# A change to a kernel

A Trainium2 kernel in raw Bass. Each change is traced through the code before it is run; then its result is given, and at the end why.

## The inputs

From the reference program:

~~~python
kernel_name = 'mk_seq_postln_d1_jaxref_r4_f06ab0'
_drawn_inputs = setup_inputs
def setup_inputs(seed: int=0):
    np.random.seed(seed)
    _w = jnp.asarray
    def _L0_attn_setup():
        import jax, jax.numpy as jnp
        import numpy as np
        D_MODEL = 256
        D_STATE = 128
        BATCH = 16
        SEQ = 512
        LN_EPS = 1e-05
        key = jax.random.key(seed)
        ks = jax.random.split(key, 4)
        x = jax.random.normal(ks[0], (BATCH, SEQ, D_MODEL), dtype=jnp.float32)
        A = jax.random.normal(ks[1], (D_STATE, D_STATE), dtype=jnp.float32) * 0.01
        B = jax.random.normal(ks[2], (D_STATE, D_MODEL), dtype=jnp.float32) * 0.01
        C = jax.random.normal(ks[3], (D_MODEL, D_STATE), dtype=jnp.float32) * 0.01
        D = jnp.ones((D_MODEL,), dtype=jnp.float32)
        gamma = jnp.ones((D_MODEL,), dtype=jnp.float32)
        beta = jnp.zeros((D_MODEL,), dtype=jnp.float32)
        return {'x': x, 'A': A, 'B': B, 'C': C, 'D': D, 'gamma': gamma, 'beta': beta}
    _L0_attn_in = _L0_attn_setup()
    def _L0_ffn_setup():
        import jax, jax.numpy as jnp
        import numpy as np
        B, S, H = (2, 1024, 256)
        I = 128
        E = 8
        TOPK = 2
        NGROUP = 2
        TOPK_GROUP = 1
        ROUTED_SCALE = 1.0
        def _silu(x):
            return x * jax.nn.sigmoid(x)
        key = jax.random.key(seed)
        ks = jax.random.split(key, 9)
        def w(k, shape, s=0.05):
            return jax.random.normal(k, shape, dtype=jnp.float32) * s
        return {'hidden_states': jax.random.normal(ks[0], (B, S, H), dtype=jnp.float32), 'router_weight': w(ks[1], (E, H)), 'correction_bias': w(ks[2], (E,)), 'w_gate': w(ks[3], (E, H, I)), 'w_up': w(ks[4], (E, H, I)), 'w_down': w(ks[5], (E, I, H)), 'sw_gate': w(ks[6], (H, I)), 'sw_up': w(ks[7], (H, I)), 'sw_down': w(ks[8], (I, H))}
    _L0_ffn_in = _L0_ffn_setup()
    _d = {'L0_attn_x': _L0_attn_in['x'], 'L0_attn_A': _L0_attn_in['A'], 'L0_attn_B': _L0_attn_in['B'], 'L0_attn_C': _L0_attn_in['C'], 'L0_attn_D': _L0_attn_in['D'], 'L0_attn_gamma': _L0_attn_in['gamma'], 'L0_attn_beta': _L0_attn_in['beta'], 'L0_ffn_router_weight': _L0_ffn_in['router_weight'], 'L0_ffn_correction_bias': _L0_ffn_in['correction_bias'], 'L0_ffn_w_gate': _L0_ffn_in['w_gate'], 'L0_ffn_w_up': _L0_ffn_in['w_up'], 'L0_ffn_w_down': _L0_ffn_in['w_down'], 'L0_ffn_sw_gate': _L0_ffn_in['sw_gate'], 'L0_ffn_sw_up': _L0_ffn_in['sw_up'], 'L0_ffn_sw_down': _L0_ffn_in['sw_down']}
    _x0 = _d['L0_attn_x']
    _d['L0_attn_x'] = jax.random.normal(jax.random.fold_in(jax.random.key(seed), 1), (2, 2048, 256), dtype=_x0.dtype)
    del _x0
    return _d
def setup_inputs(seed=0):
    import zlib
    import numpy as np
    out = dict(_drawn_inputs(seed))
    spreads = {'L0_attn_D': (1.0, 0.2), 'L0_attn_gamma': (1.0, 0.2), 'L0_attn_beta': (0.0, 0.1)}
    factors = {'L0_attn_A': 8.0, 'L0_attn_B': 6.224, 'L0_attn_C': 5.965}
    for name, (base, spread) in spreads.items():
        noise = np.random.default_rng([zlib.crc32(name.encode()), seed]).standard_normal(out[name].shape)
        drawn = base * np.exp(spread * noise) if base else spread * noise
        out[name] = jnp.asarray(drawn.astype(out[name].dtype))
    for name, factor in factors.items():
        out[name] = (out[name] * factor).astype(out[name].dtype)
    return out
~~~

## The kernel

This version passes the check below. Parts that the changes do not touch are left out, as marked.

~~~python
from contextlib import ExitStack
import concourse.bass as bass
from concourse import mybir
ALU = mybir.AluOpType
ACT = mybir.ActivationFunctionType
F32 = mybir.dt.float32
F16 = mybir.dt.float16
I32 = mybir.dt.int32
AX_X = mybir.AxisListType.X
RMAX = bass.bass_isa.ReduceOp.max
P = 128
LN_EPS = 1e-5
MET = 2.0 ** -20
def ssm_moe_kernel(nc, x, A, B, C, D, gamma, beta, router_weight, correction_bias,
                   w_gate, w_up, w_down, sw_gate, sw_up, sw_down, out):
    NB, S, DM = x.shape
    NS = A.shape[0]
    E, _, I = w_gate.shape
    KT = DM // P
    L = NB * S // P
    NCH = P // NB
    WARM = 4
    T4 = 4
    G = L // T4
    GT = T4 * P
    E1 = E + 1
    EPG = E // 2
    assert NS == P and I == P and DM == 2 * P and L % (2 * T4) == 0
    XS = 2.0 ** 11
    WTOP = 14
    CS = 2.0 ** 14
    with ExitStack() as ctx:
        def sb(name, shape, dt=F32):
            return ctx.enter_context(nc.sbuf_tensor(name, shape, dt))
        def sem(name):
            return ctx.enter_context(nc.semaphore(name))
# ... lines 37 to 52 left out
        AT = sb("AT", [P, NS])
        BT = sb("BT", [P, KT, NS])
        CT = sb("CT", [P, KT, P])
# ... lines 56 to 61 left out
        wg = sb("wg", [P, E1, KT, I])
        wu = sb("wu", [P, E1, KT, I])
        wd = sb("wd", [P, E1, DM])
        wg16 = sb("wg16", [P, 2, E1, KT, I], F16)
        wu16 = sb("wu16", [P, 2, E1, KT, I], F16)
        wmax = sb("wmax", [P, 4])
        wmax_all = sb("wmax_all", [P, 4])
        wpow = sb("wpow", [P, 4])
        wscale = sb("wscale", [P, 4])
        g_un = sb("g_un", [P, 1])
        u_un = sb("u_un", [P, 2])
        l_un = sb("l_un", [P, 1])
        late = xT[:, :, :, :].rearrange("p k l c -> p (k l c)")
        y1 = late[:, 0:T4 * DM].rearrange("p (t d) -> p t d", t=T4)
        x2 = late[:, T4 * DM:3 * T4 * DM].rearrange("p (a t d) -> p a t d", a=2, t=T4)
        sg, gu, h = (late[:, 3 * T4 * DM + i * 2 * GT:3 * T4 * DM + (i + 1) * 2 * GT].rearrange("p (b t) -> p b t", b=2)
# ... lines 78 to 90 left out
        top, second, other, mask = (sb(n, [P, T4, 2]) for n in ("top", "second", "other", "mask"))
        pick1, pick2, peak = sb("pick1", [P, T4, E]), sb("pick2", [P, T4, E]), sb("peak", [P, T4, 2])
        countdown = sb("countdown", [P, T4, E])
        comb = sb("comb", [P, T4, 2, E], F16)
        combT = sb("combT", [2 * E, GT], F16)
        pick = sb("pick", [2 * E, E, P], F16)
        bank = [ctx.enter_context(nc.psum_tensor(f"bank{i}", [P, 512], F32)) for i in range(8)]
        ps_scan = bank[0:2]
        ps_xT = bank[2:6]
        ps_g, ps_u, ps_y = bank[0:2], bank[2:4], bank[4:6]
# ... lines 101 to 110 left out
        runs_done = sem("runs_done")
        skip_done, res_done = sem("skip_done"), sem("res_done")
        wmax_part, wmax_known, wstep, weights_ready = sem("wmax_part"), sem("wmax_known"), sem("wstep"), sem("weights_ready")
        rwT_ready, rw_ready = sem("rwT_ready"), sem("rw_ready")
        gstates_ready, c_done, y1_done = sem("gstates_ready"), sem("c_done"), sem("y1_done")
        st1_done, mv1_done, scaled1, z1_done = sem("st1_done"), sem("mv1_done"), sem("scaled1"), sem("z1_done")
        st2_done, mv2_done, x2_ready = sem("st2_done"), sem("mv2_done"), sem("x2_ready")
        rstd_step, rstd1_ready, rstd2_ready, rstd3_ready = sem("rstd_step"), sem("rstd1_ready"), sem("rstd2_ready"), sem("rstd3_ready")
        x2_turned, x2_high, x2_low = sem("x2_turned"), sem("x2_high"), sem("x2_low")
        logits_done, th_done, route_step = sem("logits_done"), sem("th_done"), sem("route_step")
        comb_turned, combT_ready = sem("comb_turned"), sem("combT_ready")
        up_done, silu_done, gu_done, cb_done, h_done, down_done = (
            sem("up_done"), sem("silu_done"), sem("gu_done"), sem("cb_done"), sem("h_done"), sem("down_done"))
        z2_done, st3_done, mv3_done, out_ready, out_sent = (
            sem("z2_done"), sem("st3_done"), sem("mv3_done"), sem("out_ready"), sem("out_sent"))
        x_dram = x.rearrange("b s d -> (b s) d").rearrange("(p l) d -> p l d", l=L)
# ... lines 127 to 129 left out
        ROUTED = [(w_gate, wg), (w_up, wu)]
        SHARED = [(sw_gate, wg), (sw_up, wu)]
        NMAT, NVEC, NW = 4, 4, 6
        STEPS = 27
        block = ctx.enter_context(nc.Block())
        @block.sync
        def _(sp):
            for n, c in enumerate(chunks):
                sp.dma_start(xres[:, c * T4:(c + 1) * T4, :], x_dram[:, c * T4:(c + 1) * T4, :]).then_inc(x_in[c], 16)
                if n == 0:
                    sp.dma_start(A_sb[:, :], A).then_inc(mats_in, 16)
                    sp.dma_start(B_sb[:, :], B).then_inc(mats_in, 16)
                    sp.dma_start(C_sb[:, :, :], C.rearrange("(k p) n -> p k n", p=P)).then_inc(mats_in, 16)
                    sp.dma_start(rw_sb[:, :], router_weight).then_inc(mats_in, 16)
            sp.dma_start(D_bc[:, :], D.partition_broadcast(P)).then_inc(vecs_in, 16)
            sp.dma_start(gamma_bc[:, :], gamma.partition_broadcast(P)).then_inc(vecs_in, 16)
            sp.dma_start(beta_bc[:, :], beta.partition_broadcast(P)).then_inc(vecs_in, 16)
            sp.dma_start(cbias_bc[:, :], correction_bias.partition_broadcast(P)).then_inc(vecs_in, 16)
            for dram, tile in ROUTED:
                sp.dma_start(tile[:, 1:E1, :, :].rearrange("p e k i -> p (e k) i"),
                             dram.rearrange("e (k p) i -> p (e k) i", p=P)).then_inc(w_in, 16)
            for dram, tile in SHARED:
                sp.dma_start(tile[:, 0, :, :], dram.rearrange("(k p) i -> p k i", p=P)).then_inc(w_in, 16)
            sp.dma_start(wd[:, 1:E1, :], w_down.rearrange("e i d -> i e d")).then_inc(w_in, 16)
            sp.dma_start(wd[:, 0, :], sw_down).then_inc(w_in, 16)
            def send(g):
                sp.wait_ge(out_ready, (g + 1) * T4)
                sp.dma_start(out_dram[:, bass.ds(g * T4, T4), :], xskip[:, bass.ds(g * T4, T4), :]).then_inc(out_sent, 16)
            with sp.Fori(0, G) as g:
                send(g)
            sp.wait_ge(out_sent, 16 * G)
        @block.tensor
        def _(pe):
# ... lines 163 to 183 left out
            def scan_step(s, tile, before):
                for k in range(KT):
                    pe.matmul(ps_scan[s % 2][:, 0:P], BT[:, k, :], xT[:, k, tile, :], start=(k == 0), stop=False)
                if s:
                    pe.wait_ge(scan_tanh, s)
                pe.matmul(ps_scan[s % 2][:, 0:P], AT[:, :], before, start=False, stop=True).then_inc(scan_mm, 1)
# ... lines 190 to 226 left out
            def piece(e, g, par):
                if e in (0, 1):
                    if e == 0:
                        if not isinstance(g, int) or g:
                            pe.wait_ge(combT_ready, g)
                    else:
                        pe.wait_ge(y1_done, g * 2 + 1)
                    pe.wait_ge(gstates_ready, g + 1)
                    for j in range(2):
                        last = pe.matmul(ps_misc[:, j * DM:(j + 1) * DM], gstates[:, 2 * e + j, :],
                                         CT[:, :, :].rearrange("p k d -> p (k d)"), start=True, stop=True)
                        last.then_inc(c_done, 1)
                elif e in (5, 6):
                    half = e - 5
                    if half == 0:
                        pe.wait_ge(x2_ready, (g + 1) * T4)
                    else:
                        pe.wait_ge(x2_low, g * 2 + 1)
                    for k in range(KT):
                        for j in range(2):
                            last = pe.transpose(ps_misc[:, (k * 2 + j) * P:(k * 2 + j + 1) * P],
                                                x2[:, par, 2 * half + j, k * P:(k + 1) * P], ident[:, :])
                    last.then_inc(x2_turned, 1)
            def logits(g, par):
                pe.wait_ge(x2_low, g * 2 + 2)
                for t in range(T4):
                    n = 0
                    for px, pw in ((0, 0), (0, 1), (1, 0)):
                        for k in range(KT):
                            last = pe.matmul(ps_misc[:, t * E:(t + 1) * E], x2T[:, par, px, k, t * P:(t + 1) * P],
                                             rw16[:, pw, k, :], start=(n == 0), stop=(n == 3 * KT - 1))
                            n += 1
                last.then_inc(logits_done, 1)
            def turn_comb(g):
                pe.wait_ge(route_step, (g + 1) * STEPS)
                for t in range(T4):
                    last = pe.transpose(ps_misc16[0:2 * E, t * P:(t + 1) * P],
                                        comb[:, t, :, :].rearrange("p a e -> p (a e)"), ident16[:, :])
                last.then_inc(comb_turned, 1)
            def up(g, e, par, b):
                n = g * E1 + e
                if not isinstance(n, int) or n >= 2:
                    pe.wait_ge(gu_done, n - 1)
                if e == 0:
                    pe.wait_ge(x2_low, g * 2 + 2)
                for ps, w in ((ps_g[b], wg16), (ps_u[b], wu16)):
                    m = 0
                    for k in range(KT):
                        for pw, px in ((0, 0), (0, 1), (1, 0)):
                            last = pe.matmul(ps[:, :], w[:, pw, e, k, :], x2T[:, par, px, k, :],
                                             start=(m == 0), stop=(m == 3 * KT - 1))
                            m += 1
                last.then_inc(up_done, 1)
            def spread_comb(g, e):
                if e == 1:
                    pe.wait_ge(combT_ready, g + 1)
                pe.matmul(ps_comb[:, :], pick[:, e - 1, :], combT[:, :], start=True, stop=True).then_inc(cb_done, 1)
            def down(g, e, b):
                if e == 0:
                    pe.wait_ge(gu_done, g * E1 + 1)
                else:
                    pe.wait_ge(h_done, g * E + e)
                if e == 0 and (not isinstance(g, int) or g):
                    pe.wait_ge(z2_done, 2 * g)
                for t in range(T4):
                    last = pe.matmul(ps_y[t // 2][:, (t % 2) * DM:(t % 2 + 1) * DM], h[:, b, t * P:(t + 1) * P],
                                     wd[:, e, :], start=(e == 0 and t % 2 == 0), stop=(e == E1 - 1),
                                     skip_group_check=True)
                last.then_inc(down_done, 1)
            def group(g, par, final=False):
                for e in range(E1):
                    b = (par + e) % 2
                    if e:
                        spread_comb(g, e)
                    if e < E1 - 1:
                        up(g, e + 1, par, 1 - b)
                    elif not final:
                        up(g + 1, 0, 1 - par, 1 - b)
                    if e == 0:
                        turn_comb(g)
                    down(g, e, b)
                    if not final:
                        piece(e, g + 1, 1 - par)
                        if e == 7:
                            logits(g + 1, 1 - par)
            pe.sem_inc(runs_done, 1)
            pe.wait_ge(weights_ready, 1)
            for e in range(E1):
                piece(e, 0, 0)
            logits(0, 0)
            up(0, 0, 0, 0)
            group(0, 0)
            group(1, 1)
            with pe.Fori(1, G // 2 - 1) as two:
                group(two * 2, 0)
                group(two * 2 + 1, 1)
            group(G - 2, 0)
            group(G - 1, 1, final=True)
        @block.scalar
        def _(act):
            s = 0
            for tile in range(L - WARM, L):
                act.wait_ge(scan_mm, s + 1)
                if tile < L - 1:
                    nc.scalar.activation(run_state[:, s % 2, :], ps_scan[s % 2][:, 0:P], ACT.Tanh).then_inc(scan_tanh, 1)
# ... lines 332 to 336 left out
            for tile in range(L):
                act.wait_ge(scan_mm, s + 1)
                if tile < L - 1:
                    nc.scalar.activation(run_state[:, s % 2, :], ps_scan[s % 2][:, 0:P], ACT.Tanh).then_inc(scan_tanh, 1)
# ... lines 341 to 345 left out
            for tile in range(L):
                act.wait_ge(scan_mm, s + 1)
                nc.scalar.activation(states[:, tile, :], ps_scan[s % 2][:, 0:P], ACT.Tanh).then_inc(scan_tanh, 1)
                s += 1
            act.wait_ge(met_known, 1)
            runs_met = act.value_load(met[0:1, 0:1], min_val=0, max_val=1)
            with act.If(runs_met == 0):
                act.sem_inc(fb_tanh, 1)
                with act.Fori(0, NCH) as c:
                    with act.Fori(0, L // 2) as l:
                        for j in range(2):
                            act.wait_ge(fb_mm, c * L + l * 2 + (j + 1))
                            nc.scalar.activation(states[:, l * 2 + j, :].rearrange("p (b c) -> p c b", b=NB)[:, c, :],
                                                 ps_scan[j][:, 0:NB], ACT.Tanh).then_inc(fb_kept, 1)
                            nc.scalar.activation(fb_state[:, j, :], ps_scan[j][:, 0:NB], ACT.Tanh).then_inc(fb_tanh, 1)
            def piece(e, g, par):
                if e in (6, 7):
                    half = e - 6
                    act.wait_ge(x2_turned, g * 2 + half + 1)
                    nc.scalar.activation(
                        x2T[:, par, 0, :, half * 2 * P:(half + 1) * 2 * P],
                        ps_misc[:, :].rearrange("p (k t) -> p k t", k=KT), ACT.Copy, scale=XS).then_inc(x2_high, 1)
                elif e == 8:
                    act.wait_ge(logits_done, g + 1)
                    if not isinstance(g, int) or g:
                        act.wait_ge(route_step, g * STEPS)
                    nc.scalar.activation(th[:, :, :], ps_misc[:, 0:T4 * E].rearrange("p (t e) -> p t e", t=T4),
                                         ACT.Tanh, scale=l_un[:, 0:1]).then_inc(th_done, 1)
            def silu(g, e, b):
                n = g * E1 + e
                act.wait_ge(up_done, n + 1)
                if not isinstance(n, int) or n >= 2:
                    act.wait_ge(gu_done, n - 1)
                nc.scalar.activation(sg[:, b, :], ps_g[b][:, :], ACT.Silu, scale=g_un[:, 0:1]).then_inc(silu_done, 1)
            def group(g, par, final=False):
                for e in range(E1):
                    silu(g, e, (par + e) % 2)
                    if e == 0:
                        act.wait_ge(comb_turned, g + 1)
                        if not isinstance(g, int) or g:
                            act.wait_ge(cb_done, g * E)
                        nc.scalar.activation(combT[:, :], ps_misc16[0:2 * E, 0:GT], ACT.Copy).then_inc(combT_ready, 1)
                    if not final:
                        piece(e, g + 1, 1 - par)
            act.wait_ge(weights_ready, 1)
            for e in range(E1):
                piece(e, 0, 0)
# ... lines 393 to 400 left out
        def _(dve):
# ... lines 402 to 413 left out
            dve.wait_ge(vecs_in, 16 * NVEC)
            nc.vector.tensor_scalar(D_bc[:, :], D_bc[:, :], 1.0, None, ALU.add).then_inc(wstep, 1)
            dve.wait_ge(wstep, 1)
            for c in range(L // T4):
                dve.wait_ge(x_in[c], 16)
                nc.vector.tensor_tensor(xskip[:, c * T4:(c + 1) * T4, :], xres[:, c * T4:(c + 1) * T4, :],
                                        D_bc[:, :].unsqueeze(1).to_broadcast([P, T4, DM]), ALU.mult).then_inc(skip_done, 1)
            dve.wait_ge(w_in, 16 * NW)
            nc.vector.memset(wmax[:, :], 0.0).then_inc(wstep, 1)
            dve.wait_ge(wstep, 2)
            for i, w in enumerate((wg, wu)):
                nc.vector.tensor_reduce(wmax[:, i:i + 1], w[:, :, :, :].rearrange("p e k i -> p (e k i)"), AX_X, ALU.max,
                                        apply_absolute_value=True).then_inc(wmax_part, 1)
            dve.wait_ge(rwT_ready, 1)
            nc.vector.tensor_reduce(wmax[:, 2:3], rwT[:, :, :].rearrange("p k e -> p (k e)"), AX_X, ALU.max,
                                    apply_absolute_value=True).then_inc(wmax_part, 1)
            dve.wait_ge(wmax_known, 1)
            nc.vector.tensor_scalar(wpow[:, :], wmax_all[:, :], 2.0 ** -60, None, ALU.max).then_inc(wstep, 1)
            dve.wait_ge(wstep, 3)
            nc.vector.tensor_scalar(wpow[:, :].bitcast(I32), wpow[:, :].bitcast(I32), 0x7F800000, None,
                                    ALU.bitwise_and).then_inc(wstep, 1)
            dve.wait_ge(wstep, 4)
            nc.vector.tensor_scalar(wscale[:, :].bitcast(I32), wpow[:, :].bitcast(I32), -1.0,
                                    float((2 * 127 + WTOP) << 23), ALU.mult, ALU.add).then_inc(wstep, 1)
            UN = 2.0 ** -WTOP / XS
            nc.vector.tensor_scalar(g_un[:, :], wpow[:, 0:1], UN, None, ALU.mult).then_inc(wstep, 1)
            nc.vector.tensor_scalar(u_un[:, 0:1], wpow[:, 1:2], UN, None, ALU.mult).then_inc(wstep, 1)
            nc.vector.tensor_scalar(u_un[:, 1:2], wpow[:, 1:2], UN / CS, None, ALU.mult).then_inc(wstep, 1)
            nc.vector.tensor_scalar(l_un[:, :], wpow[:, 2:3], 0.5 * UN, None, ALU.mult).then_inc(wstep, 1)
            dve.wait_ge(wstep, 9)
            step = 9
            for i, (w, w16) in enumerate(((wg, wg16), (wu, wu16))):
                flat = w[:, :, :, :].rearrange("p e k i -> p (e k i)")
                high, low = (w16[:, a, :, :, :].rearrange("p e k i -> p (e k i)") for a in range(2))
                nc.vector.tensor_scalar(high, flat, wscale[:, i:i + 1], None, ALU.mult).then_inc(wstep, 1)
                step += 1
                dve.wait_ge(wstep, step)
                nc.vector.scalar_tensor_tensor(low, flat, wscale[:, i:i + 1], high, ALU.mult, ALU.subtract).then_inc(wstep, 1)
                step += 1
            flat = rwT[:, :, :].rearrange("p k e -> p (k e)")
            high, low = (rw16[:, a, :, :].rearrange("p k e -> p (k e)") for a in range(2))
            nc.vector.tensor_scalar(high, flat, wscale[:, 2:3], None, ALU.mult).then_inc(wstep, 1)
            step += 1
            dve.wait_ge(wstep, step)
            nc.vector.scalar_tensor_tensor(low, flat, wscale[:, 2:3], high, ALU.mult, ALU.subtract).then_inc(weights_ready, 1)
            dve.wait_ge(scan_tanh, WARM + 2 * L)
            nc.vector.tensor_tensor(met_diff[:, :, :],
                                    states[:, L - 1, :].rearrange("p (b c) -> p b c", b=NB)[:, :, 0:NCH - 1],
                                    seed[:, :, 1:NCH], ALU.subtract).then_inc(met_step, 1)
            dve.wait_ge(met_step, 1)
            nc.vector.tensor_reduce(met_row[:, 0:1], met_diff[:, :, :].rearrange("p b c -> p (b c)"), AX_X, ALU.max,
                                    apply_absolute_value=True).then_inc(met_part, 1)
            dve.wait_ge(met_all, 1)
            nc.vector.tensor_scalar(met[:, :], met_row[:, 1:2], MET, None, ALU.is_le).then_inc(met_known, 1)
            def stats(k, g, src, ready, st_sem, mv_sem, t0, t1):
                for t in range(t0, t1):
                    nc.vector.bn_stats(st[:, k, t, :], src(t)).then_inc(st_sem, 1)
                dve.wait_ge(st_sem, g * T4 + t1)
                nc.vector.memset(carrier[:, :], 0.0)
                for t in range(t0, t1):
                    nc.vector.bn_aggr(mv[:, k, t, :], st[:, k, t, :]).then_inc(mv_sem, 1)
            def piece(e, g, par):
                if e in (1, 2):
                    e -= 1
                    dve.wait_ge(c_done, g * T4 + 2 * (e + 1))
                    nc.vector.tensor_tensor(y1[:, 2 * e:2 * e + 2, :], ps_misc[:, :].rearrange("p (j d) -> p j d", j=2),
                                            xskip[:, bass.ds(g * T4 + 2 * e, 2), :], ALU.add).then_inc(y1_done, 1)
                    dve.wait_ge(y1_done, g * 2 + (e + 1))
                    stats(0, g, lambda t: y1[:, t, :], None, st1_done, mv1_done, 2 * e, 2 * e + 2)
                elif e == 3:
                    dve.wait_ge(mv1_done, (g + 1) * T4)
                    for t in range(T4):
                        nc.vector.scalar_tensor_tensor(y1[:, t, :], y1[:, t, :], mv[:, 0, t, 0:1], gamma_bc[:, :],
                                                       ALU.subtract, ALU.mult).then_inc(scaled1, 1)
                    dve.wait_ge(rstd1_ready, g + 1)
                    for t in range(T4):
                        dve.wait_ge(scaled1, g * T4 + (t + 1))
                        nc.vector.scalar_tensor_tensor(y1[:, t, :], y1[:, t, :], rstd[:, 0, 1, t:t + 1],
                                                       xres[:, g * T4 + t, :], ALU.mult, ALU.add).then_inc(z1_done, 1)
                elif e == 4:
                    dve.wait_ge(z1_done, (g + 1) * T4)
                    stats(1, g, lambda t: y1[:, t, :], None, st2_done, mv2_done, 0, T4)
                elif e == 5:
                    dve.wait_ge(rstd2_ready, g + 1)
                    dve.wait_ge(mv2_done, (g + 1) * T4)
                    for t in range(T4):
                        nc.vector.tensor_scalar(x2[:, par, t, :], y1[:, t, :], mv[:, 1, t, 0:1],
                                                rstd[:, 1, 1, t:t + 1], ALU.subtract, ALU.mult).then_inc(x2_ready, 1)
                elif e in (6, 7):
                    half = e - 6
                    dve.wait_ge(x2_high, g * 2 + half + 1)
                    nc.vector.scalar_tensor_tensor(
                        x2T[:, par, 1, :, half * 2 * P:(half + 1) * 2 * P],
                        ps_misc[:, :].rearrange("p (k t) -> p k t", k=KT), XS,
                        x2T[:, par, 0, :, half * 2 * P:(half + 1) * 2 * P], ALU.mult, ALU.subtract).then_inc(x2_low, 1)
            def route(g):
                done = 0
                tt, ts = nc.vector.tensor_tensor, nc.vector.tensor_scalar
                def then(ins):
                    nonlocal done
                    done += 1
                    ins.then_inc(route_step, 1)
                    dve.wait_ge(route_step, g * STEPS + done)
                def over_experts(v):
                    return v.to_broadcast([P, T4, E])
                def first_greatest(onehot, v):
                    then(nc.vector.tensor_reduce(peak[:, :, 0], v, AX_X, ALU.max))
                    then(tt(onehot, v, over_experts(peak[:, :, 0:1]), ALU.is_equal))
                    then(tt(onehot, onehot, countdown[:, :, :], ALU.mult))
                    then(nc.vector.tensor_reduce(peak[:, :, 0], onehot, AX_X, ALU.max))
                    then(tt(onehot, onehot, over_experts(peak[:, :, 0:1]), ALU.is_equal))
                dve.wait_ge(th_done, g + 1)
                then(ts(score[:, :, :], th[:, :, :], 0.5, 0.5, ALU.mult, ALU.add))
                then(tt(choice[:, :, :], score[:, :, :], cbias_bc[:, :].unsqueeze(1).to_broadcast([P, T4, E]), ALU.add))
                by2 = choice[:, :, :].rearrange("p t (q a) -> p t q a", a=2)
                tt(more[:, :, :], by2[:, :, :, 0], by2[:, :, :, 1], ALU.max)
                then(tt(less[:, :, :], by2[:, :, :, 0], by2[:, :, :, 1], ALU.min))
                more2 = more[:, :, :].rearrange("p t (q a) -> p t q a", a=2)
                less2 = less[:, :, :].rearrange("p t (q a) -> p t q a", a=2)
                tt(top[:, :, :], more2[:, :, :, 0], more2[:, :, :, 1], ALU.max)
                tt(second[:, :, :], more2[:, :, :, 0], more2[:, :, :, 1], ALU.min)
                then(tt(other[:, :, :], less2[:, :, :, 0], less2[:, :, :, 1], ALU.max))
                then(tt(second[:, :, :], second[:, :, :], other[:, :, :], ALU.max))
                then(tt(top[:, :, :], top[:, :, :], second[:, :, :], ALU.add))
                tt(mask[:, :, 0:1], top[:, :, 0:1], top[:, :, 1:2], ALU.is_ge)
                then(tt(mask[:, :, 1:2], top[:, :, 0:1], top[:, :, 1:2], ALU.is_lt))
                by_group = choice[:, :, :].rearrange("p t (q a) -> p t q a", q=2)
                then(tt(by_group, by_group, mask[:, :, :].unsqueeze(3).to_broadcast([P, T4, 2, EPG]), ALU.mult))
                first_greatest(pick1[:, :, :], choice[:, :, :])
                then(nc.vector.scalar_tensor_tensor(choice[:, :, :], pick1[:, :, :], -1e30, choice[:, :, :], ALU.mult, ALU.add))
                first_greatest(pick2[:, :, :], choice[:, :, :])
                then(tt(pick1[:, :, :], pick1[:, :, :], pick2[:, :, :], ALU.add))
                then(tt(pick1[:, :, :], pick1[:, :, :], score[:, :, :], ALU.mult))
                then(nc.vector.tensor_reduce(peak[:, :, 0], pick1[:, :, :], AX_X, ALU.add))
                then(ts(peak[:, :, 1], peak[:, :, 0], 1e-20, 1.0 / CS, ALU.add, ALU.mult))
                then(nc.vector.reciprocal(peak[:, :, 0], peak[:, :, 1]))
                then(tt(pick1[:, :, :], pick1[:, :, :], over_experts(peak[:, :, 0:1]), ALU.mult))
                if not isinstance(g, int) or g:
                    dve.wait_ge(comb_turned, g)
                then(nc.vector.tensor_copy(comb[:, :, 0, :], pick1[:, :, :]))
                then(tt(comb[:, :, 1, :], pick1[:, :, :], comb[:, :, 0, :], ALU.subtract))
                assert done == STEPS, done
            def inner(g, e, b):
                n = g * E1 + e
                dve.wait_ge(silu_done, n + 1)
                if not isinstance(n, int) or n >= 2:
                    dve.wait_ge(down_done, n - 1)
                if e == 0:
                    nc.vector.scalar_tensor_tensor(h[:, b, :], ps_u[b][:, :], u_un[:, 0:1], sg[:, b, :],
                                                   ALU.mult, ALU.mult).then_inc(gu_done, 1)
                else:
                    nc.vector.scalar_tensor_tensor(gu[:, b, :], ps_u[b][:, :], u_un[:, 1:2], sg[:, b, :],
                                                   ALU.mult, ALU.mult).then_inc(gu_done, 1)
                    dve.wait_ge(gu_done, n + 1)
                    dve.wait_ge(cb_done, g * E + e)
                    nc.vector.tensor_tensor(h[:, b, :], ps_comb[:, :], gu[:, b, :], ALU.mult).then_inc(h_done, 1)
            def close(step, g, par):
                if step == 0:
                    dve.wait_ge(down_done, (g + 1) * E1)
                    for j in range(2):
                        part = x2[:, par, 2 * j:2 * j + 2, :]
                        nc.vector.tensor_tensor(part, ps_y[j][:, :].rearrange("p (j d) -> p j d", j=2), part,
                                                ALU.add).then_inc(z2_done, 1)
                    dve.wait_ge(z2_done, (g + 1) * 2)
                    stats(2, g, lambda t: x2[:, par, t, :], None, st3_done, mv3_done, 0, T4)
                else:
                    dve.wait_ge(rstd3_ready, g + 1)
                    dve.wait_ge(mv3_done, (g + 1) * T4)
                    for t in range(T4):
                        nc.vector.tensor_scalar(xskip[:, g * T4 + t, :], x2[:, par, t, :], mv[:, 2, t, 0:1],
                                                rstd[:, 2, 1, t:t + 1], ALU.subtract, ALU.mult).then_inc(out_ready, 1)
            def group(g, par, first=False, final=False):
                for e in range(E1):
                    inner(g, e, (par + e) % 2)
                    if e in (0, 1) and not first:
                        close(e, g - 1, 1 - par)
                    if not final:
                        piece(e, g + 1, 1 - par)
                        if e == E1 - 1:
                            route(g + 1)
            dve.wait_ge(res_done, L // T4)
            dve.wait_ge(skip_done, L // T4)
            for e in range(E1):
                piece(e, 0, 0)
# ... lines 598 to 604 left out
            group(G - 1, 1, final=True)
            close(0, G - 1, 1)
            close(1, G - 1, 1)
        @block.gpsimd
        def _(pool):
            nc.gpsimd.memset(ident[:, :], 0.0).then_inc(const_step, 1)
            pool.wait_ge(const_step, 1)
            nc.gpsimd.affine_select(out=ident[:, :], in_=ident[:, :], compare_op=ALU.not_equal, fill=1.0, base=0,
                                    pattern=[[-1, P]], channel_multiplier=1).then_inc(consts, 1)
            pool.wait_ge(consts, 1)
            nc.gpsimd.tensor_copy(ident16[:, :], ident[:, :]).then_inc(consts, 1)
            nc.gpsimd.memset(pick[:, :, :], 0.0).then_inc(const_step, 1)
            pool.wait_ge(const_step, 2)
            for a in range(2):
                nc.gpsimd.affine_select(out=pick[:, :, :], in_=pick[:, :, :], compare_op=ALU.not_equal, fill=1.0,
                                        base=-a * E, pattern=[[-1, E], [0, P]], channel_multiplier=1).then_inc(const_step, 1)
                pool.wait_ge(const_step, 3 + a)
            for e in range(E):
                nc.gpsimd.memset(countdown[:, :, e:e + 1], float(E - e))
            nc.gpsimd.memset(eps[:, :], LN_EPS)
            nc.gpsimd.memset(neghalf[:, :], -0.5).then_inc(const_step, 1)
            pool.wait_ge(const_step, 5)
            pool.wait_ge(vecs_in, 16 * NVEC)
            pool.wait_ge(wmax_part, 3)
            nc.gpsimd.partition_all_reduce(wmax_all[:, :], wmax[:, :], P, RMAX).then_inc(wmax_known, 1)
            pool.wait_ge(xT_turned, len(pairs))
            for c in range(L // T4):
                pool.wait_ge(skip_done, c + 1)
                nc.gpsimd.tensor_tensor(xres[:, c * T4:(c + 1) * T4, :], xres[:, c * T4:(c + 1) * T4, :],
                                        beta_bc[:, :].unsqueeze(1).to_broadcast([P, T4, DM]), ALU.add).then_inc(res_done, 1)
            pool.wait_ge(met_part, 1)
            nc.gpsimd.partition_all_reduce(met_row[:, 1:2], met_row[:, 0:1], P, RMAX).then_inc(met_all, 1)
            def copy_states(g):
                if not isinstance(g, int) or g:
                    pool.wait_ge(c_done, g * T4)
                nc.gpsimd.tensor_copy(gstates[:, :, :], states[:, bass.ds(g * T4, T4), :]).then_inc(gstates_ready, 1)
            def rsqrt(k, g, mv_sem, ready, count):
                pool.wait_ge(mv_sem, (g + 1) * T4)
                nc.gpsimd.tensor_tensor(rstd[:, k, 0, :], mv[:, k, :, 1], eps[:, :], ALU.add).then_inc(rstd_step, 1)
                pool.wait_ge(rstd_step, count + 1)
                nc.gpsimd.tensor_tensor(rstd[:, k, 1, :], rstd[:, k, 0, :], neghalf[:, :], ALU.pow).then_inc(ready, 1)
            pool.wait_ge(runs_done, 1)
            copy_states(0)
            rsqrt(0, 0, mv1_done, rstd1_ready, 0)
            rsqrt(1, 0, mv2_done, rstd2_ready, 1)
            def ahead_of(g):
                rsqrt(0, g + 1, mv1_done, rstd1_ready, g * 3 + 2)
                rsqrt(1, g + 1, mv2_done, rstd2_ready, g * 3 + 3)
            copy_states(1)
            ahead_of(0)
            with pool.Fori(1, G - 1) as g:
                copy_states(g + 1)
                rsqrt(2, g - 1, mv3_done, rstd3_ready, g * 3 + 1)
                ahead_of(g)
            rsqrt(2, G - 2, mv3_done, rstd3_ready, (G - 1) * 3 + 1)
            rsqrt(2, G - 1, mv3_done, rstd3_ready, (G - 1) * 3 + 2)
_INS = ["L0_attn_x", "L0_attn_A", "L0_attn_B", "L0_attn_C", "L0_attn_D", "L0_attn_gamma", "L0_attn_beta",
        "L0_ffn_router_weight", "L0_ffn_correction_bias", "L0_ffn_w_gate", "L0_ffn_w_up", "L0_ffn_w_down",
        "L0_ffn_sw_gate", "L0_ffn_sw_up", "L0_ffn_sw_down"]
def kernel(**inputs):
# ... lines 665 to 669 left out
    for name in _INS:
        a = np.ascontiguousarray(inputs[name])
        arrays[f"in_{name}_dram"] = a
        args.append(nc.dram_tensor(f"in_{name}_dram", a.shape, mybir.dt.from_np(a.dtype), kind="ExternalInput").ap())
    shape = inputs["L0_attn_x"].shape
    args.append(nc.dram_tensor("out_0_dram", shape, F32, kind="ExternalOutput").ap())
# ... lines 676 to 679 left out
~~~

## The check

Each version is built for the chip and then run in the instruction-level simulator with its race detector on. The run must end, and the outputs must be finite and agree with the reference within bounds. A version can fail by a data race, a semaphore race, a deadlock, NaN or inf, wrong values, a read of memory that it has not written, or a refusal by the build. The simulator fills memory that was never written with NaN and refuses most reads of bytes that still belong to an earlier tile.

## Change 1, to the kernel above

~~~diff
--- before.py
+++ after.py
@@ -64,6 +64,7 @@
         wd = sb("wd", [P, E1, DM])
         wg16 = sb("wg16", [P, 2, E1, KT, I], F16)
         wu16 = sb("wu16", [P, 2, E1, KT, I], F16)
+        wd16 = sb("wd16", [P, 2, E1, DM], F16)
         wmax = sb("wmax", [P, 4])
         wmax_all = sb("wmax_all", [P, 4])
         wpow = sb("wpow", [P, 4])
@@ -71,6 +72,7 @@
         g_un = sb("g_un", [P, 1])
         u_un = sb("u_un", [P, 2])
         l_un = sb("l_un", [P, 1])
+        y_un = sb("y_un", [P, 2])
         late = xT[:, :, :, :].rearrange("p k l c -> p (k l c)")
         y1 = late[:, 0:T4 * DM].rearrange("p (t d) -> p t d", t=T4)
         x2 = late[:, T4 * DM:3 * T4 * DM].rearrange("p (a t d) -> p a t d", a=2, t=T4)
@@ -91,6 +93,7 @@
         top, second, other, mask = (sb(n, [P, T4, 2]) for n in ("top", "second", "other", "mask"))
         pick1, pick2, peak = sb("pick1", [P, T4, E]), sb("pick2", [P, T4, E]), sb("peak", [P, T4, 2])
         countdown = sb("countdown", [P, T4, E])
+        h16 = sb("h16", [P, 3, 2, GT], F16)
         comb = sb("comb", [P, T4, 2, E], F16)
         combT = sb("combT", [2 * E, GT], F16)
         pick = sb("pick", [2 * E, E, P], F16)
@@ -119,8 +122,9 @@
         x2_turned, x2_high, x2_low = sem("x2_turned"), sem("x2_high"), sem("x2_low")
         logits_done, th_done, route_step = sem("logits_done"), sem("th_done"), sem("route_step")
         comb_turned, combT_ready = sem("comb_turned"), sem("combT_ready")
-        up_done, silu_done, gu_done, cb_done, h_done, down_done = (
-            sem("up_done"), sem("silu_done"), sem("gu_done"), sem("cb_done"), sem("h_done"), sem("down_done"))
+        up_done, silu_done, gu_done, cb_done, h_done, h_high, h_low, down_done = (
+            sem("up_done"), sem("silu_done"), sem("gu_done"), sem("cb_done"), sem("h_done"),
+            sem("h_high"), sem("h_low"), sem("down_done"))
         z2_done, st3_done, mv3_done, out_ready, out_sent = (
             sem("z2_done"), sem("st3_done"), sem("mv3_done"), sem("out_ready"), sem("out_sent"))
         x_dram = x.rearrange("b s d -> (b s) d").rearrange("(p l) d -> p l d", l=L)
@@ -280,20 +284,21 @@
             def spread_comb(g, e):
                 if e == 1:
                     pe.wait_ge(combT_ready, g + 1)
+                if e > 1 or not isinstance(g, int) or g:
+                    pe.wait_ge(h_done, g * E + (e - 1))
                 pe.matmul(ps_comb[:, :], pick[:, e - 1, :], combT[:, :], start=True, stop=True).then_inc(cb_done, 1)
-            def down(g, e, b):
-                if e == 0:
-                    pe.wait_ge(gu_done, g * E1 + 1)
-                else:
-                    pe.wait_ge(h_done, g * E + e)
+            def down(g, e):
+                pe.wait_ge(h_low, g * E1 + (e + 1))
                 if e == 0 and (not isinstance(g, int) or g):
                     pe.wait_ge(z2_done, 2 * g)
                 for t in range(T4):
-                    last = pe.matmul(ps_y[t // 2][:, (t % 2) * DM:(t % 2 + 1) * DM], h[:, b, t * P:(t + 1) * P],
-                                     wd[:, e, :], start=(e == 0 and t % 2 == 0), stop=(e == E1 - 1),
-                                     skip_group_check=True)
+                    for m, (ph, pw) in enumerate(((0, 0), (0, 1), (1, 0))):
+                        last = pe.matmul(ps_y[t // 2][:, (t % 2) * DM:(t % 2 + 1) * DM],
+                                         h16[:, e % 3, ph, t * P:(t + 1) * P], wd16[:, pw, e, :],
+                                         start=(e == 0 and t % 2 == 0 and m == 0),
+                                         stop=(e == E1 - 1 and m == 2), skip_group_check=True)
                 last.then_inc(down_done, 1)
-            def group(g, par, final=False):
+            def group(g, par, first=False, final=False):
                 for e in range(E1):
                     b = (par + e) % 2
                     if e:
@@ -304,24 +309,27 @@
                         up(g + 1, 0, 1 - par, 1 - b)
                     if e == 0:
                         turn_comb(g)
-                    down(g, e, b)
+                        if not first:
+                            down(g - 1, E1 - 1)
+                    else:
+                        down(g, e - 1)
                     if not final:
                         piece(e, g + 1, 1 - par)
                         if e == 7:
                             logits(g + 1, 1 - par)
-            pe.sem_inc(runs_done, 1)
             pe.wait_ge(weights_ready, 1)
             for e in range(E1):
                 piece(e, 0, 0)
             logits(0, 0)
             up(0, 0, 0, 0)
-            group(0, 0)
+            group(0, 0, first=True)
             group(1, 1)
             with pe.Fori(1, G // 2 - 1) as two:
                 group(two * 2, 0)
                 group(two * 2 + 1, 1)
             group(G - 2, 0)
             group(G - 1, 1, final=True)
+            down(G - 1, E1 - 1)
         @block.scalar
         def _(act):
             s = 0
@@ -377,9 +385,19 @@
                 if not isinstance(n, int) or n >= 2:
                     act.wait_ge(gu_done, n - 1)
                 nc.scalar.activation(sg[:, b, :], ps_g[b][:, :], ACT.Silu, scale=g_un[:, 0:1]).then_inc(silu_done, 1)
+            def high(g, e, b):
+                n = g * E1 + e
+                if e:
+                    act.wait_ge(h_done, g * E + e)
+                else:
+                    act.wait_ge(gu_done, n + 1)
+                if not isinstance(n, int) or n >= 3:
+                    act.wait_ge(down_done, n - 2)
+                nc.scalar.activation(h16[:, e % 3, 0, :], h[:, b, :], ACT.Copy).then_inc(h_high, 1)
             def group(g, par, final=False):
                 for e in range(E1):
                     silu(g, e, (par + e) % 2)
+                    high(g, e, (par + e) % 2)
                     if e == 0:
                         act.wait_ge(comb_turned, g + 1)
                         if not isinstance(g, int) or g:
@@ -424,6 +442,8 @@
             for i, w in enumerate((wg, wu)):
                 nc.vector.tensor_reduce(wmax[:, i:i + 1], w[:, :, :, :].rearrange("p e k i -> p (e k i)"), AX_X, ALU.max,
                                         apply_absolute_value=True).then_inc(wmax_part, 1)
+            nc.vector.tensor_reduce(wmax[:, 3:4], wd[:, :, :].rearrange("p e d -> p (e d)"), AX_X, ALU.max,
+                                    apply_absolute_value=True).then_inc(wmax_part, 1)
             dve.wait_ge(rwT_ready, 1)
             nc.vector.tensor_reduce(wmax[:, 2:3], rwT[:, :, :].rearrange("p k e -> p (k e)"), AX_X, ALU.max,
                                     apply_absolute_value=True).then_inc(wmax_part, 1)
@@ -436,19 +456,24 @@
             nc.vector.tensor_scalar(wscale[:, :].bitcast(I32), wpow[:, :].bitcast(I32), -1.0,
                                     float((2 * 127 + WTOP) << 23), ALU.mult, ALU.add).then_inc(wstep, 1)
             UN = 2.0 ** -WTOP / XS
+            HS = 2.0 ** 15 / (DM * DM * 4)
             nc.vector.tensor_scalar(g_un[:, :], wpow[:, 0:1], UN, None, ALU.mult).then_inc(wstep, 1)
-            nc.vector.tensor_scalar(u_un[:, 0:1], wpow[:, 1:2], UN, None, ALU.mult).then_inc(wstep, 1)
-            nc.vector.tensor_scalar(u_un[:, 1:2], wpow[:, 1:2], UN / CS, None, ALU.mult).then_inc(wstep, 1)
             nc.vector.tensor_scalar(l_un[:, :], wpow[:, 2:3], 0.5 * UN, None, ALU.mult).then_inc(wstep, 1)
-            dve.wait_ge(wstep, 9)
-            step = 9
-            for i, (w, w16) in enumerate(((wg, wg16), (wu, wu16))):
-                flat = w[:, :, :, :].rearrange("p e k i -> p (e k i)")
-                high, low = (w16[:, a, :, :, :].rearrange("p e k i -> p (e k i)") for a in range(2))
-                nc.vector.tensor_scalar(high, flat, wscale[:, i:i + 1], None, ALU.mult).then_inc(wstep, 1)
+            nc.vector.tensor_scalar(y_un[:, 1:2], wpow[:, 3:4], wpow[:, 0:1], 2.0 ** -WTOP / HS, ALU.mult, ALU.mult).then_inc(wstep, 1)
+            dve.wait_ge(wstep, 8)
+            nc.vector.tensor_scalar(u_un[:, 0:1], wscale[:, 0:1], 2.0 ** -WTOP * UN * HS, None, ALU.mult).then_inc(wstep, 1)
+            nc.vector.tensor_scalar(u_un[:, 1:2], wscale[:, 0:1], 2.0 ** -WTOP * UN * HS / CS, None, ALU.mult).then_inc(wstep, 1)
+            nc.vector.tensor_scalar(y_un[:, 0:1], y_un[:, 1:2], wpow[:, 1:2], None, ALU.mult).then_inc(wstep, 1)
+            step = 11
+            for i, flat, parts in (
+                    (0, wg[:, :, :, :].rearrange("p e k i -> p (e k i)"), wg16[:, :, :, :, :].rearrange("p a e k i -> p a (e k i)")),
+                    (1, wu[:, :, :, :].rearrange("p e k i -> p (e k i)"), wu16[:, :, :, :, :].rearrange("p a e k i -> p a (e k i)")),
+                    (3, wd[:, :, :].rearrange("p e d -> p (e d)"), wd16[:, :, :, :].rearrange("p a e d -> p a (e d)"))):
+                nc.vector.tensor_scalar(parts[:, 0, :], flat, wscale[:, i:i + 1], None, ALU.mult).then_inc(wstep, 1)
                 step += 1
                 dve.wait_ge(wstep, step)
-                nc.vector.scalar_tensor_tensor(low, flat, wscale[:, i:i + 1], high, ALU.mult, ALU.subtract).then_inc(wstep, 1)
+                nc.vector.scalar_tensor_tensor(parts[:, 1, :], flat, wscale[:, i:i + 1], parts[:, 0, :],
+                                               ALU.mult, ALU.subtract).then_inc(wstep, 1)
                 step += 1
             flat = rwT[:, :, :].rearrange("p k e -> p (k e)")
             high, low = (rw16[:, a, :, :].rearrange("p k e -> p (k e)") for a in range(2))
@@ -465,7 +490,7 @@
                                     apply_absolute_value=True).then_inc(met_part, 1)
             dve.wait_ge(met_all, 1)
             nc.vector.tensor_scalar(met[:, :], met_row[:, 1:2], MET, None, ALU.is_le).then_inc(met_known, 1)
-            def stats(k, g, src, ready, st_sem, mv_sem, t0, t1):
+            def stats(k, g, src, st_sem, mv_sem, t0, t1):
                 for t in range(t0, t1):
                     nc.vector.bn_stats(st[:, k, t, :], src(t)).then_inc(st_sem, 1)
                 dve.wait_ge(st_sem, g * T4 + t1)
@@ -479,7 +504,7 @@
                     nc.vector.tensor_tensor(y1[:, 2 * e:2 * e + 2, :], ps_misc[:, :].rearrange("p (j d) -> p j d", j=2),
                                             xskip[:, bass.ds(g * T4 + 2 * e, 2), :], ALU.add).then_inc(y1_done, 1)
                     dve.wait_ge(y1_done, g * 2 + (e + 1))
-                    stats(0, g, lambda t: y1[:, t, :], None, st1_done, mv1_done, 2 * e, 2 * e + 2)
+                    stats(0, g, lambda t: y1[:, t, :], st1_done, mv1_done, 2 * e, 2 * e + 2)
                 elif e == 3:
                     dve.wait_ge(mv1_done, (g + 1) * T4)
                     for t in range(T4):
@@ -492,7 +517,7 @@
                                                        xres[:, g * T4 + t, :], ALU.mult, ALU.add).then_inc(z1_done, 1)
                 elif e == 4:
                     dve.wait_ge(z1_done, (g + 1) * T4)
-                    stats(1, g, lambda t: y1[:, t, :], None, st2_done, mv2_done, 0, T4)
+                    stats(1, g, lambda t: y1[:, t, :], st2_done, mv2_done, 0, T4)
                 elif e == 5:
                     dve.wait_ge(rstd2_ready, g + 1)
                     dve.wait_ge(mv2_done, (g + 1) * T4)
@@ -557,7 +582,7 @@
                 n = g * E1 + e
                 dve.wait_ge(silu_done, n + 1)
                 if not isinstance(n, int) or n >= 2:
-                    dve.wait_ge(down_done, n - 1)
+                    dve.wait_ge(h_low, n - 1)
                 if e == 0:
                     nc.vector.scalar_tensor_tensor(h[:, b, :], ps_u[b][:, :], u_un[:, 0:1], sg[:, b, :],
                                                    ALU.mult, ALU.mult).then_inc(gu_done, 1)
@@ -572,10 +597,11 @@
                     dve.wait_ge(down_done, (g + 1) * E1)
                     for j in range(2):
                         part = x2[:, par, 2 * j:2 * j + 2, :]
-                        nc.vector.tensor_tensor(part, ps_y[j][:, :].rearrange("p (j d) -> p j d", j=2), part,
-                                                ALU.add).then_inc(z2_done, 1)
+                        nc.vector.scalar_tensor_tensor(part, ps_y[j][:, :].rearrange("p (j d) -> p j d", j=2), y_un[:, 0:1],
+                                                       part, ALU.mult, ALU.add).then_inc(z2_done, 1)
+                elif step == 1:
                     dve.wait_ge(z2_done, (g + 1) * 2)
-                    stats(2, g, lambda t: x2[:, par, t, :], None, st3_done, mv3_done, 0, T4)
+                    stats(2, g, lambda t: x2[:, par, t, :], st3_done, mv3_done, 0, T4)
                 else:
                     dve.wait_ge(rstd3_ready, g + 1)
                     dve.wait_ge(mv3_done, (g + 1) * T4)
@@ -585,12 +611,12 @@
             def group(g, par, first=False, final=False):
                 for e in range(E1):
                     inner(g, e, (par + e) % 2)
-                    if e in (0, 1) and not first:
-                        close(e, g - 1, 1 - par)
                     if not final:
                         piece(e, g + 1, 1 - par)
                         if e == E1 - 1:
                             route(g + 1)
+                    if e in (0, 1, 2) and not first:
+                        close(e, g - 1, 1 - par)
             dve.wait_ge(res_done, L // T4)
             dve.wait_ge(skip_done, L // T4)
             for e in range(E1):
@@ -605,6 +631,7 @@
             group(G - 1, 1, final=True)
             close(0, G - 1, 1)
             close(1, G - 1, 1)
+            close(2, G - 1, 1)
         @block.gpsimd
         def _(pool):
             nc.gpsimd.memset(ident[:, :], 0.0).then_inc(const_step, 1)
@@ -625,7 +652,7 @@
             nc.gpsimd.memset(neghalf[:, :], -0.5).then_inc(const_step, 1)
             pool.wait_ge(const_step, 5)
             pool.wait_ge(vecs_in, 16 * NVEC)
-            pool.wait_ge(wmax_part, 3)
+            pool.wait_ge(wmax_part, 4)
             nc.gpsimd.partition_all_reduce(wmax_all[:, :], wmax[:, :], P, RMAX).then_inc(wmax_known, 1)
             pool.wait_ge(xT_turned, len(pairs))
             for c in range(L // T4):
@@ -643,20 +670,32 @@
                 nc.gpsimd.tensor_tensor(rstd[:, k, 0, :], mv[:, k, :, 1], eps[:, :], ALU.add).then_inc(rstd_step, 1)
                 pool.wait_ge(rstd_step, count + 1)
                 nc.gpsimd.tensor_tensor(rstd[:, k, 1, :], rstd[:, k, 0, :], neghalf[:, :], ALU.pow).then_inc(ready, 1)
+            def low(g, e, b):
+                pool.wait_ge(h_high, g * E1 + (e + 1))
+                nc.gpsimd.tensor_tensor(h16[:, e % 3, 1, :], h[:, b, :], h16[:, e % 3, 0, :], ALU.subtract).then_inc(h_low, 1)
             pool.wait_ge(runs_done, 1)
             copy_states(0)
             rsqrt(0, 0, mv1_done, rstd1_ready, 0)
             rsqrt(1, 0, mv2_done, rstd2_ready, 1)
-            def ahead_of(g):
-                rsqrt(0, g + 1, mv1_done, rstd1_ready, g * 3 + 2)
-                rsqrt(1, g + 1, mv2_done, rstd2_ready, g * 3 + 3)
-            copy_states(1)
-            ahead_of(0)
-            with pool.Fori(1, G - 1) as g:
-                copy_states(g + 1)
-                rsqrt(2, g - 1, mv3_done, rstd3_ready, g * 3 + 1)
-                ahead_of(g)
-            rsqrt(2, G - 2, mv3_done, rstd3_ready, (G - 1) * 3 + 1)
+            def group(g, par, first=False, final=False):
+                count = g * 3 + (2 if first else 1)
+                if not final:
+                    copy_states(g + 1)
+                for e in range(E1):
+                    low(g, e, (par + e) % 2)
+                    if e == 1 and not first:
+                        rsqrt(2, g - 1, mv3_done, rstd3_ready, count)
+                    elif e == 2 and not final:
+                        rsqrt(0, g + 1, mv1_done, rstd1_ready, count + (0 if first else 1))
+                    elif e == 4 and not final:
+                        rsqrt(1, g + 1, mv2_done, rstd2_ready, count + (1 if first else 2))
+            group(0, 0, first=True)
+            group(1, 1)
+            with pool.Fori(1, G // 2 - 1) as two:
+                group(two * 2, 0)
+                group(two * 2 + 1, 1)
+            group(G - 2, 0)
+            group(G - 1, 1, final=True)
             rsqrt(2, G - 1, mv3_done, rstd3_ready, (G - 1) * 3 + 2)
 _INS = ["L0_attn_x", "L0_attn_A", "L0_attn_B", "L0_attn_C", "L0_attn_D", "L0_attn_gamma", "L0_attn_beta",
         "L0_ffn_router_weight", "L0_ffn_correction_bias", "L0_ffn_w_gate", "L0_ffn_w_up", "L0_ffn_w_down",
~~~

### Trace

1. The hunks in diff order.
- SBUF: new `wd16`, `y_un`, `h16`. Semaphores: new `h_high`, `h_low`.
- TensorE: `spread_comb` gains a wait on `h_done`. `down` reads `h16` slot `e % 3` and `wd16`, waits on `h_low`, and runs one expert later. `pe.sem_inc(runs_done, 1)` is deleted. A last `down(G - 1, E1 - 1)` is added.
- ScalarE: new `high` writes `h16[..., 0]`.
- VectorE: a fourth `wmax` reduction, new scales in `u_un` and `y_un`, and a split of `wd`. `stats` loses an argument. `inner` waits on `h_low`. `close` has three steps, moved behind `piece` and `route`, and scales `ps_y` by `y_un`.
- GpSimd: `wmax_part` is awaited at 4. `low` writes `h16[..., 1]`. The group loop is rewritten, with `rsqrt` placed at e = 1, 2 and 4.

2. Space. `wd16` is 2·9·256·2 = 9216 bytes per partition and `h16` is 3·2·512·2 = 6144. With L = 32, `xT`, `xres` and `xskip`, if they hold the whole sequence in fp32, take 98304 together and `states` 16384. Six weight tiles take 55296, and `x2T` at 2·2·2·512·2 takes 8192. With `h16` this makes 184320, and the visible small tiles add roughly 15 KB. That is under 208 KiB, but some declarations are left out, so the total is not exact. Nothing printed points to overflow.

3. Weight scales. Are the `wstep` counts right? `D_bc` gives 1, the memset 2, the clamp 3, the mask 4, `wscale` 5, `g_un` 6, `l_un` 7, `y_un[1]` 8. `dve.wait_ge(wstep, 8)` therefore covers `wscale` and `y_un[1]` before they are read. Three more reach 11, matching `step = 11`. The first high part makes 12, and its wait at 12 precedes the low part that reads it.
Column 3 of `wmax` is written after the memset was awaited, and the four increments of `wmax_part` match GpSimd's wait at 4.

4. Values. `wscale` is 2^14/pow. `u_un` is UN·HS/pow_g, so h is scaled by HS/(pow_g·pow_u), with HS = 2^15/262144 = 1/8. The product with `wd16` adds 2^14/pow_d. `y_un[0]` = pow_d·pow_g·2^-14/HS·pow_u cancels all of it. For routed experts, 1/CS in `u_un[1]` meets CS in `comb` as before. The algebra closes.

5. `h16` reuse. `high` for n waits on `down_done >= n - 2`, meaning down(n-3) has finished with the same slot: n = 3 waits for 1, n = 9 waits for 7. Nine experts over three slots keep `e % 3` equal to `n % 3`. `low` waits on `h_high >= n + 1`, and `down` waits on `h_low >= n + 1`. In `inner`, `h_low >= n - 1` says low(n-2) has finished with `h[:, b]`, and low(n-2) itself followed high(n-2). Both readers of the old h are closed.

6. `ps_comb`. With `down` delayed, does spread_comb overwrite a bank that VectorE still reads? `pe.wait_ge(h_done, g * E + (e - 1))` closes this: e = 2 in group 0 waits for 1, and e = 1 in group 1 waits for 8.

7. `ps_y`. down(g, 0) with its start waits on `z2_done >= 2 * g`, so both bank reads of group g-1 are over. close(0, g-1) waits on `down_done >= 9g`. TensorE issues down(g-1, 8) in trip e = 0 of group g, with no dependence on that close, so there is no cycle here.

8. GpSimd group counts. Group 0 starts at count 2: `rsqrt(0)` uses 2 and `rsqrt(1)` uses 3. Group 1 has count 4 and uses 4, 5, 6. A middle group g = 4 uses 13, 14, 15. The final group uses (G-1)·3+1, and the tail uses +2. All are contiguous.
Does the placement cycle? At e = 1, close(1) on VectorE supplies `mv3_done` before inner(2) is needed. At e = 2, piece(2) supplies `mv1_done`, and VectorE needs rstd1 only in piece 3. At e = 4, piece(4) supplies `mv2_done`, consumed in piece 5. These close.

9. Operands. `low` has GpSimd reading only SBUF (`h`, `h16`), which is legal given that GpSimd cannot access PSUM. The new VectorE instruction in `close` takes one PSUM tensor and one SBUF tensor, plus a pointer scalar, within the one-PSUM-tensor limit.

10. The deleted increment. Who now raises `runs_done`? The diff removes `pe.sem_inc(runs_done, 1)`, the only printed increment. GpSimd still has `pool.wait_ge(runs_done, 1)` ahead of `copy_states(0)`. No added line increments this semaphore. Parts of the tensor block between `scan_step` and `piece` are left out. Nothing printed suggests a second increment there, and the old placement immediately ahead of the main phase served this single wait.

11. Following it through. `runs_done` stays 0, so GpSimd stops before `copy_states(0)` and `gstates_ready` stays 0. Once past `weights_ready`, TensorE enters `piece(0, 0, 0)` and waits at `pe.wait_ge(gstates_ready, g + 1)`, which is 1. With no `c_done`, VectorE stops in piece(1) at `c_done >= 2`. ScalarE stops in piece(6) at `x2_turned >= 1`. SP stops at `out_ready >= 4`. No remaining instruction can raise `runs_done`.
Could the earlier work release it? The `wmax_known`, `res_done` and `met_all` increments all precede the wait on GpSimd and do not touch this semaphore. The stall therefore occurs on every schedule, whether or not the runs met.

12. Weighing. The `h16` ring, `ps_comb`, `ps_y`, the scales and the counts close by quoted lines. The remaining fault is the orphaned wait on `runs_done`, certain on the printed lines and met before any group starts. The forecast is a hang of all engines, qualified only by the left-out lines that might hold another increment.

Verdict before the run: it deadlocks (chance of passing: 4 in 100).

### Result

The version deadlocked.

~~~text
DeadlockException: Deadlock detected!
simulate(): machine quiescent with 46 timeline(s) still parked — deadlock:
  core 0 I-2694: parked on SemWait { wait: SyncWait { sync_type: semaphore, id: 150, ant_name: Some("x2_turned"), wait_mode: sem_ge_imm, wait_value: Some(1), wait_reg: None }, receive_overhead_ns: 8 }
  core 0 I-3287: parked on SemWait { wait: SyncWait { sync_type: semaphore, id: 137, ant_name: Some("c_done"), wait_mode: sem_ge_imm, wait_value: Some(2), wait_reg: None }, receive_overhead_ns: 7 }
[cut]
~~~

## Trying a fix

Steps 10 and 11 found this fault: the deleted `pe.sem_inc(runs_done, 1)` leaves GpSimd before `copy_states(0)`. The message's `c_done` wait for 2 is VectorE's in piece 1, and `x2_turned` for 1 is ScalarE's in piece 6. The other parked timelines are cut.

~~~diff
--- before.py
+++ after.py
@@ -318,4 +318,5 @@
                         if e == 7:
                             logits(g + 1, 1 - par)
+            pe.sem_inc(runs_done, 1)
             pe.wait_ge(weights_ready, 1)
             for e in range(E1):
~~~

The increment returns at its old place, behind TensorE's scan phase, so GpSimd copies the first states and `gstates_ready` reaches 1. It adds no memory, and the single wait for 1 matches it. The risk is what the stall hid: the new order of `down`, `close` and `low`, the `h16` ring and the use of the new scales in `inner` and `close` now run for the first time. Their waits and counts close on recount, which leaves mainly the omitted lines and the numerical bounds as doubts. Chance of passing: 92 in 100.

The patched version passed the check.

The pass confirms that the restored increment ends the stall and that the new orders and scales, which the stall had hidden, meet the check; the patched version was not run on a chip. The patch cures the fault and gives up only the deletion of `pe.sem_inc(runs_done, 1)`. "behind TensorE's scan phase" rests on left-out lines. Right behind `pe.wait_ge(weights_ready, 1)`, ahead of the first `piece`, would also serve, untested.

## Why change 1 failed

The rule comes from the code: a `wait_ge` needs an increment that can reach its value. Before the change, TensorE's bare `sem_inc` ahead of its main phase supplied it for GpSimd's one wait.

On a chip the failing version would hang too (not run): the Trainium skill on debugging hangs names unsatisfiable semaphore waits as a cause. Whether the restored bare `sem_inc` orders all earlier scan work depends partly on left-out lines, and the simulator pass does not settle that for the chip.

The trace in hindsight. The forecast was right, and by the real cause. Step 10 decided it, by searching for who raises `runs_done`; step 11 predicted both waits that the message prints. Recounted, these hold: `wstep` reaches 8, then 11; `HS` = 1/8; the listed tiles sum to 184320 bytes; `count` for g = 4 gives 13, 14, 15. Step 2 left the space total open because declarations are left out, and the build of the patched version found room. Step 10 rested partly on left-out TensorE lines; the deadlock, and the pass once the one line was back, bear its reading out. The pass also shows that the `h16` ring, `y_un` scales and delayed `down` meet the check.

To carry over. When a change deletes an increment of a semaphore, bare or attached to an instruction, look up every wait on that semaphore in every engine's block and confirm that the increments that remain can still reach its value.
